# A change to a kernel

A Trainium2 kernel in raw Bass for eight cores. Each change is traced through the code before it is run; then its result is given, and at the end why.

## The inputs

From the reference program:

~~~python
kernel_name = 'mk_adaln_d1_jaxref_2048_691d61'
~~~

The reference program's inputs, by name, type and shape, before any split over the cores:

~~~text
L0_attn_x: float32 [4, 2048, 2048]
L0_attn_Wq: float32 [2048, 2048]
L0_attn_Wk: float32 [2048, 2048]
L0_attn_Wv: float32 [2048, 2048]
L0_attn_Wg: float32 [2048, 48]
L0_attn_Wo: float32 [2048, 2048]
L0_ffn_w_gating: float32 [2, 2048, 8192]
L0_ffn_w_linear: float32 [8192, 2048]
L0_c: float32 [4, 2048]
L0_wmod: float32 [2048, 12288]
~~~

## The kernel

This version passes the check below. Parts that the changes do not touch are left out, as marked.

~~~python
import numpy as np
import ml_dtypes
import concourse.bass as bass
import concourse.mybir as mybir
from concourse.bass_utils import run_bass_kernel_spmd
F32 = mybir.dt.float32
BF16 = mybir.dt.bfloat16
U8 = mybir.dt.uint8
ALU = mybir.AluOpType
AF = mybir.ActivationFunctionType
AX = mybir.AxisListType
BF = ml_dtypes.bfloat16
H, HD, D, NT, OT = 16, 128, 2048, 2048, 1024
NDC = 16
NHC = 64
KAPPA = float(HD) ** -0.5
INVIS = -2097152.0
THR_MIN = -1048576.0
CUR = 4194304.0
KEYOFF = -32768.0
EPS = 1e-5
def _blocks(s):
    own = [2 * j + s for j in range(8)]
    oth = [2 * j for j in range(8)] if s == 1 else [15] + [2 * j - 1 for j in range(1, 8)]
    return own, oth
def _perm_ids(s):
    own, oth = _blocks(s)
    return np.concatenate([np.arange(b * 128, b * 128 + 128) for b in own + oth])
def _consts_for_parity(s):
# ... lines 30 to 35 left out
    c["cosk"] = np.tile(ck, (2, 1)).astype(BF)
# ... lines 37 to 49 left out
    cu = np.zeros((OT, 32), np.float32)
    cu[np.arange(OT), np.arange(OT) // 64] = CUR
    c["curadd"] = np.ascontiguousarray(
        cu.reshape(8, 128, 32).transpose(1, 0, 2).reshape(128, 256)).astype(BF)
# ... lines 54 to 57 left out
    Z = np.zeros((128, 128), np.float32)
    first = np.concatenate([B1, B2 if s == 1 else Z, B1, B2], 1)
    gen = np.concatenate([B1, B2, B1, B2], 1)
    c["swam"] = np.concatenate([first, gen], 1).astype(BF)
    c["tri"] = (KEYOFF * (tk > tq).astype(np.float32)).astype(BF)
    return c
MOD_ORDER = [x for dc in range(16) for x in (16 + dc, dc)] + list(range(32, 96))
def _stage(ins):
    x = np.asarray(ins["L0_attn_x"], dtype=np.float32)
    def f32(n):
        return np.asarray(ins[n], np.float32)
    qkv = np.stack([f32("L0_attn_W" + n).reshape(16, 128, 16, 128) for n in "qkv"])
    wm = f32("L0_wmod").reshape(16, 128, 96, 128)[:, :, MOD_ORDER, :]
    shared = {
# ... lines 72 to 74 left out
        "wg": np.ascontiguousarray(f32("L0_attn_Wg").reshape(16, 128, 48).transpose(1, 0, 2)),
        "wu": np.ascontiguousarray(
            f32("L0_ffn_w_gating").reshape(2, 16, 128, 64, 128).transpose(3, 2, 0, 1, 4)),
        "wl": np.ascontiguousarray(
# ... lines 79 to 83 left out
    for core in range(8):
# ... lines 85 to 89 left out
        m["xoT"] = np.ascontiguousarray(
            x[b][perm[:OT]].T.reshape(16, 128, OT).transpose(1, 0, 2))
        m["cT"] = np.ascontiguousarray(f32("L0_c")[b].reshape(16, 128).T)
        maps.append(m)
    return maps
def _slots():
    out = []
    for g in range(2):
# ... lines 98 to 110 left out
        if g == 1:
            for o in (0, 8):
                for c in range(4):
                    out.append(("D", g, [(o + c, 0, 512, 0)]))
    return out
SLOTS = _slots()
NSL = len(SLOTS)
LAST_OF_G = {max(i for i, s in enumerate(SLOTS) if s[1] == g): g for g in range(2)}
WSEQ = {p: k for k, p in enumerate(i for i, s in enumerate(SLOTS) if s[0] == "W")}
PV_AT = {}
for _p, _s in enumerate(SLOTS):
    PV_AT.setdefault(_p + (3 if _s[0] == "W" else 2), []).append(_p)
G_END = {g: p + 2 for p, g in LAST_OF_G.items()}
N_MM = {"Q": 16, "K": 16, "V": 64}
COST = {"Q": 1.0, "K": 1.0, "V": 0.26}
def _long_tiles(h):
    n = h + 1
    if n == H:
        return []
    return [("Q", n, 0), ("Q", n, 1), ("K", n, 0), ("K", n, 1), ("K", n, 2), ("K", n, 3),
            ("V", n, 0), ("V", n, 1), ("V", n, 2), ("V", n, 3)]
def _small_at(h):
    n = h + 1
    at = {1: [("VC", h, 0)], 11: [("OT", h, 0)]}
    if h < 13:
        at[8] = [("MG", h, 0)]
        at[18] = [("MG", h, 1)]
    if h >= 1:
        at[5] = [("OT", h - 1, 1)]
    if n < H:
        at[16] = [("SC", n, 0)]
        at[20] = [("T", n, 0)]
        at[21] = [("T", n, 1)]
    return at
MG_OF = [("MG", c // 5, 0 if c % 5 < 3 else 1) for c in range(64)]
MG_BLOCKS = {t: [c for c in range(64) if MG_OF[c] == t] for t in MG_OF}
def _pace(h):
    tiles = _long_tiles(h)
    costs = [COST[t[0]] for t in tiles for _ in range(N_MM[t[0]])]
    ends = [int(x) for x in np.cumsum([N_MM[t[0]] for t in tiles])]
    total = sum(costs)
    counts, done_at, i, acc = [], {}, 0, 0.0
    for p in range(NSL):
        n0 = i
        while i < len(costs) and (acc < total * (p + 1) / NSL - 1e-6 or p == NSL - 1):
            acc += costs[i]
            i += 1
        counts.append(i - n0)
        done_at[p] = [t for t, en in zip(tiles, ends) if n0 < en <= i]
    return counts, done_at
PACE = [_pace(h) for h in range(H)]
SMALL = [_small_at(h) for h in range(H)]
START_TILES = [("Q", 0, 0), ("Q", 0, 1), ("K", 0, 0), ("K", 0, 1), ("K", 0, 2), ("K", 0, 3),
               ("V", 0, 0), ("V", 0, 1), ("GT", 0, 0), ("V", 0, 2), ("V", 0, 3),
               ("SC", 0, 0), ("T", 0, 0), ("T", 0, 1)]
PE_ORDER = list(START_TILES)
for _h in range(H):
    for _p in range(NSL):
        PE_ORDER.append(("S", _h, _p))
        PE_ORDER += SMALL[_h].get(_p, [])
        PE_ORDER += PACE[_h][1][_p]
PE_ORDER.append(("OT", H - 1, 1))
F_TILES = [t for t in PE_ORDER if t[0] != "S"]
F_NO = {t: i for i, t in enumerate(F_TILES)}
ACT_KINDS = ("Q", "K", "VC", "OT", "T", "GT", "SC")
DVE_KINDS = ("V", "MG", "SC")
ACT_NO, DVE_NO = {}, {}
for _t in F_TILES:
    if _t[0] in ACT_KINDS:
        ACT_NO[_t] = len(ACT_NO) + 1
    if _t[0] in DVE_KINDS:
        DVE_NO[_t] = len(DVE_NO) + 1
START_BANK = {("K", 0, 0): 0, ("K", 0, 1): 1, ("K", 0, 2): 2, ("K", 0, 3): 3,
              ("Q", 0, 0): 4, ("Q", 0, 1): 5}
F_BANK, F_BEFORE = {}, {}
_kf, _ks, _held = 0, 0, {}
for _t in PE_ORDER:
    if _t in START_BANK:
        F_BANK[_t] = START_BANK[_t]
    elif _t[0] in ("Q", "K", "V"):
        F_BANK[_t] = 6 + _kf % 2
        _kf += 1
    else:
        F_BANK[_t] = 4 + _ks % 2
        _ks += 1
    F_BEFORE[_t] = _held.get(F_BANK[_t])
    _held[F_BANK[_t]] = _t
def _rope_pos(h):
    at = {}
    for p in range(NSL):
        for t in PACE[h][1][p]:
            if t[0] in "QK" and t[2] % 2 == 1:
                at.setdefault(min(p + 2, NSL - 1), []).append(
                    0 if t[0] == "Q" else 1 + t[2] // 2)
    return at
WO_EARLY, WO_FROM = 6, 12
WO_COUNT = [0 if p < WO_FROM else WO_EARLY * 16 * (p - WO_FROM + 1) // (NSL - WO_FROM)
            - WO_EARLY * 16 * (p - WO_FROM) // (NSL - WO_FROM) for p in range(NSL)]
_cum = [sum(WO_COUNT[:p + 1]) for p in range(NSL)]
WO_DONE = {p: [u for u in range(WO_EARLY) if (_cum[p - 1] if p else 0) < 16 * (u + 1) <= _cum[p]]
           for p in range(NSL)}
WO_BANK = [6 + u % 2 if u < 8 else (6, 7, 4, 5)[u % 4] for u in range(32)]
WO_PRIOR = [max([v for v in range(u) if WO_BANK[v] == WO_BANK[u]], default=None) for u in range(32)]
STAT_AT = {}
_v = 0
for _u in range(8, 32):
    STAT_AT[_u] = []
    for _ in range(2):
        if _v <= _u - 2:
            STAT_AT[_u].append(_v)
            _v += 1
STAT_AT[32] = list(range(_v, 32))
UP_ORDER = [(hc, hf) for hf in range(2) for hc in range(3)] + \
           [(hc, hf) for hc in range(3, NHC) for hf in range(2)]
UP_NO = {u: k for k, u in enumerate(UP_ORDER)}
MOD_SLOT = [i % 8 for i in range(32)] + [i % 4 for i in range(64)]
MOD_AFTER = {3: 0, 6: 1, 9: 2, 12: 3, 15: 4}
MOD_VAL, MOD_PRIOR = [], []
_cnt, _lastin = {}, {}
for _i, _s in enumerate(MOD_SLOT):
    _cnt[_s] = _cnt.get(_s, 0) + 16
    MOD_VAL.append(_cnt[_s])
    MOD_PRIOR.append(_lastin.get(_s))
    _lastin[_s] = _i
def build_nc():
    nc = bass.Bass("TRN2", target_bir_lowering=False)
    def din(name, shape, dt=F32):
        return nc.dram_tensor(name, list(shape), dt, kind="ExternalInput").ap()
    xtok = din("xtok", (NT, D))
    xoT = din("xoT", (128, NDC, OT))
    wqkv = din("wqkv", (H, 128, 3, NDC, 128))
    wo = din("wo", (NDC, 128, NDC, 128))
    wg = din("wg", (128, NDC, 48))
    wu = din("wu", (NHC, 128, 2, NDC, 128))
    wl = din("wl", (NDC, 128, NHC, 128))
    wmod = din("wmod", (96, 128, NDC, 128))
    cT = din("cT", (128, 16))
# ... lines 248 to 251 left out
    am_c = din("ameans", (128, 256), BF16)
    cmpadd_c = din("cmpadd", (128, 256), BF16)
    curadd_c = din("curadd", (128, 256), BF16)
    swam_c = din("swam", (128, 1024), BF16)
    tri_c = din("tri", (128, 128), BF16)
    outT = nc.dram_tensor("outT", [D, OT], F32, kind="ExternalOutput").ap()
    x2_dr = nc.dram_tensor("x2_dr", [128, NDC, OT], F32, kind="Internal").ap()
    sem = nc.alloc_semaphore
    c0_ld, c1_ld, wg_ld = sem("c0_ld"), sem("c1_ld"), sem("wg_ld")
    x_ld = [sem(f"x_ld{i}") for i in range(4)]
    wm_ld = [sem(f"wm_ld{i}") for i in range(8)]
    w_ld = [sem(f"w_ld{i}") for i in range(2)]
    sw_ld = [sem(f"sw_ld{i}") for i in range(2)]
    wo_ld = [sem(f"wo_ld{i}") for i in range(NDC)]
    xo_ld = [sem(f"xo_ld{i}") for i in range(NDC)]
    wu_ld = [sem(f"wu_ld{i}") for i in range(3)]
    wl_ld = [sem(f"wl_ld{i}") for i in range(8)]
    x2r_ld = [sem(f"x2r_ld{i}") for i in range(2)]
    out_st = [sem(f"out_st{i}") for i in range(2)]
    x2_st = sem("x2_st")
    silu_e, silu_rdy = sem("silu_e"), sem("silu_rdy")
    dve_ln, st_rdy, act_ln, rs_rdy, nm_rdy = (
        sem("dve_ln"), sem("st_rdy"), sem("act_ln"), sem("rs_rdy"), sem("nm_rdy"))
    xn_rdy, xt_full, xt_evA, xt_evV = sem("xn_rdy"), sem("xt_full"), sem("xt_evA"), sem("xt_evV")
    gm_done, mod_ev, hsc_rdy, gate_e, gate_rdy = (
        sem("gm_done"), sem("mod_ev"), sem("hsc_rdy"), sem("gate_e"), sem("gate_rdy"))
    init_rdy = sem("init_rdy")
    f_full, f_evA, f_evV = sem("f_full"), sem("f_evA"), sem("f_evV")
    s_full, p_rdy, pw_rdy, p_used = sem("s_full"), sem("p_rdy"), sem("pw_rdy"), sem("p_used")
    o_done, cmp_rdy, cmb, cmb_k = sem("o_done"), sem("cmp_rdy"), sem("cmb"), sem("cmb_k")
    rope_mul, rope_done, kc_rdy = sem("rope_mul"), sem("rope_done"), sem("kc_rdy")
    pc_rdy, rank_k, tin_rdy = sem("pc_rdy"), sem("rank_k"), sem("tin_rdy")
    wo_ps, x2_rdy, x2b_rdy, sq_rdy, sq_free = (
        sem("wo_ps"), sem("x2_rdy"), sem("x2b_rdy"), sem("sq_rdy"), sem("sq_free"))
    mod2_k, mod2_rdy, var_k, var_rdy, ln2_a, rstd_rdy, mr_rdy = (
        sem("mod2_k"), sem("mod2_rdy"), sem("var_k"), sem("var_rdy"), sem("ln2_a"),
        sem("rstd_rdy"), sem("mr_rdy"))
    t1_k, t2_rdy, h2_rdy = sem("t1_k"), sem("t2_rdy"), sem("h2_rdy")
    up_ps, gel_rdy, act_rdy = sem("up_ps"), sem("gel_rdy"), sem("act_rdy")
    dn_ps, wl_used, res_rdy = sem("dn_ps"), sem("wl_used"), sem("res_rdy")
    AMAX = 210688
    arena = nc.alloc_sbuf_tensor("ARENA", [128, AMAX], U8)
    PS = nc.alloc_psum_tensor("PS", [128, 8, 512], F32)
    def V_(off, shape, dt):
        per = int(np.prod(shape[1:])) * mybir.dt.size(dt)
        assert off % 32 == 0 and off + per <= AMAX, (off, per)
        ap = arena[0:shape[0], off:off + per].bitcast(dt)
        if len(shape) > 2:
            names = [f"d{i}" for i in range(1, len(shape))]
            ap = ap.rearrange("p (" + " ".join(names) + ") -> p " + " ".join(names),
                              **{n: shape[i + 1] for i, n in enumerate(names)})
        return ap
    A, B, C, DD = 0, 65536, 131072, 163840
    hT = V_(A, [128, NDC, NT], BF16)
    wqkv_sb = V_(B, [128, 2, 3, NDC, 128], BF16)
    K_sb = V_(B + 24576, [128, 2, NT], BF16)
    Q_sb = V_(B + 32768, [128, 2, OT], BF16)
    V_sb = V_(B + 36864, [128, 2, 16, 130], BF16)
    T_sb = V_(B + 45184, [128, 2, OT], BF16)
    raw = V_(B + 49280, [128, 2, 1024], BF16)
    swp = V_(B + 53376, [128, 2, 1024], BF16)
    P_sb = V_(B + 57472, [128, 4, 512], BF16)
    Tin = V_(B + 61568, [128, 8, 128], BF16)
    oT = V_(C, [128, 2, H, 512], BF16)
    cos = V_(DD, [128, NT], BF16)
    sin = V_(DD + 4096, [128, NT], BF16)
    eexp = V_(DD + 8192, [128, NT], BF16)
    ident = V_(DD + 12288, [128, 128], BF16)
    tri = V_(DD + 12544, [128, 128], BF16)
    am = V_(DD + 12800, [128, 256], BF16)
    curadd = V_(DD + 13312, [128, 256], BF16)
    cmpadd = V_(DD + 13824, [128, 256], BF16)
    swam = V_(DD + 14336, [128, 2, 512], BF16)
    SC0 = DD + 32768
    gates = V_(SC0, [128, 8, 48], F32)
    wg_sb = V_(SC0 + 1536, [128, NDC, 48], BF16)
# ... lines 328 to 339 left out
    SM = SC0 + 12800
# ... lines 341 to 345 left out
    silu = V_(SM + 672, [128, 16], BF16)
    mv = V_(SM + 704, [128, 16, 2], F32)
    rstd1 = V_(SM + 832, [128, 16], F32)
    nmr = V_(SM + 896, [128, 16], F32)
    clsc = V_(SM + 960, [128, 48], F32)
    x_sb = V_(C, [128, 4, D], F32)
    bnst = V_(SC0 + 10496, [128, 4, 4, 6], F32)
    XN_OFF = [B + 12288, B + 16384, B + 20480, B + 57472]
    xn = [V_(o, [128, D], BF16) for o in XN_OFF]
    WM_OFF = [DD + 16384 + 4096 * i for i in range(4)] + [B + 45184, B + 28672, B + 49280, B + 53376]
    wm_sb = [V_(o, [128, NDC, 128], BF16) for o in WM_OFF]
    wo_sb = [V_(DD + 16384 + 4096 * dc if dc < 4 else A + 4096 * dc, [128, NDC, 128], BF16)
             for dc in range(NDC)]
    x2 = V_(B, [128, NDC, OT], F32)
    h2 = V_(C, [128, 2, NDC, 512], BF16)
    wu_sb = V_(DD, [128, 3, 2, NDC, 128], BF16)
    t2 = V_(A + 12288, [128, 2, 512], BF16)
    x2b = V_(SC0, [128, 2, 512], BF16)
    sqr = V_(SC0 + 2048, [128, 2, 512], BF16)
    varr = V_(SC0 + 4096, [128, 512], F32)
    rstdr = V_(SC0 + 6144, [128, 512], F32)
    mrr = V_(SC0 + 8192, [128, 512], F32)
    gel = V_(SC0 + 10240, [128, 2, 512], BF16)
    ones = V_(SC0 + 12288, [128, 128], BF16)
    act_lo = V_(A, [128, 32, OT], BF16)
    act_hi = V_(B, [128, 32, OT], BF16)
    WL_OFF = [DD + 24576, DD + 8192, DD + 16384, DD] + [C + 8192 * i for i in range(4)]
    wl_sb = [V_(o, [128, 32, 128], BF16) for o in WL_OFF]
    x2r = V_(SC0, [128, 2, OT], F32)
    def act_at(hc):
        return act_lo[:, hc, :] if hc < 32 else act_hi[:, hc - 32, :]
    def bank(b):
        return PS[:, b, :]
    OALL = PS[:, 0:4, :]
    NF = len(F_TILES)
    def sync_program(e):
        e.dma_start(out=csb, in_=cT).then_inc(c0_ld, 16)
        e.dma_start(out=ident, in_=ident_c).then_inc(c0_ld, 16)
        def load_x(t):
            if t >= 4:
                e.wait_ge(xn_rdy, t - 3)
            e.dma_start(out=x_sb[:, t % 4, :], in_=xtok[t * 128:(t + 1) * 128, :]
                        ).then_inc(x_ld[t % 4], 16)
        for t in range(NDC):
            load_x(t)
        for dst, src in ((cos, cos_c), (sin, sin_c), (eexp, eexp_c), (tri, tri_c), (am, am_c),
                         (cmpadd, cmpadd_c), (curadd, curadd_c),
                         (swam.rearrange("p a n -> p (a n)"), swam_c)):
            e.dma_start(out=dst, in_=src).then_inc(c1_ld, 16)
        def load_xo(dc):
            e.dma_start(out=x2[:, dc, :], in_=xoT[:, dc, :]).then_inc(xo_ld[dc], 16)
        for h in range(H):
            if h == H - 1:
                e.wait_ge(f_full, F_NO[("V", H - 2, 3)] + 1)
                for dc in range(3):
                    load_xo(dc)
            for i in range(3):
                p = 3 * h + i
                second = ("Q", h, 1) if i == 0 else ("K", h, 2 * i - 1)
                e.wait_ge(f_evA, ACT_NO[second])
                if p >= 2:
                    e.wait_ge(rope_done, p - 1)
                e.dma_start(out=swp[0:64, p % 2, :], in_=raw[64:128, p % 2, :]
                            ).then_inc(sw_ld[p % 2], 16)
                e.dma_start(out=swp[64:128, p % 2, :], in_=raw[0:64, p % 2, :]
                            ).then_inc(sw_ld[p % 2], 16)
        e.wait_ge(f_full, F_NO[("V", H - 1, 3)] + 1)
        for dc in range(3, 6):
            load_xo(dc)
        e.wait_ge(f_full, NF)
        for dc in range(6, NDC):
            load_xo(dc)
        for u in range(32):
            hf, dc = u // 16, u % 16
            e.wait_ge(x2_rdy, u + 1)
            e.dma_start(out=x2_dr[:, dc, hf * 512:(hf + 1) * 512],
                        in_=x2[:, dc, hf * 512:(hf + 1) * 512]).then_inc(x2_st, 16)
        e.wait_ge(x2_st, 32 * 16)
        e.wait_ge(h2_rdy, 32)
        outv = outT.rearrange("(c p) t -> p c t", p=128)
        def load_x2r(dc):
            if dc >= 2:
                e.wait_ge(out_st[dc % 2], 16 * (dc // 2))
            e.dma_start(out=x2r[:, dc % 2, :], in_=x2_dr[:, dc, :]).then_inc(x2r_ld[dc % 2], 16)
        load_x2r(0)
        load_x2r(1)
        for dc in range(NDC):
# ... lines 433 to 438 left out
    def gpsimd_program(e):
        def load_mod(c):
            if c >= 36:
                e.wait_ge(f_full, F_NO[MG_OF[c - 36]] + 1)
            elif MOD_PRIOR[c] is not None:
                e.wait_ge(gm_done, MOD_PRIOR[c] + 1)
            e.dma_start(out=wm_sb[MOD_SLOT[c]], in_=wmod[c]).then_inc(wm_ld[MOD_SLOT[c]], 16)
        def load_qkv(h):
            for part in range(3):
                e.dma_start(out=wqkv_sb[:, h % 2, part], in_=wqkv[h, :, part]
                            ).then_inc(w_ld[h % 2], 16)
# ... lines 450 to 460 left out
                load_mod(32 + c)
            if h + 2 < H:
                e.wait_ge(f_full, F_NO[("V", h, 3)] + 1)
                load_qkv(h + 2)
            for c in MG_BLOCKS.get(("MG", h, 1), ()):
                load_mod(32 + c)
        def load_wo(dc):
            e.dma_start(out=wo_sb[dc], in_=wo[dc]).then_inc(wo_ld[dc], 16)
        e.wait_ge(f_full, F_NO[MG_OF[63]] + 1)
        for dc in range(4):
            load_wo(dc)
        e.wait_ge(f_full, F_NO[("V", H - 1, 3)] + 1)
        for dc in range(4, NDC):
            load_wo(dc)
        def load_up(hc):
            e.dma_start(out=wu_sb[:, hc % 3], in_=wu[hc]).then_inc(wu_ld[hc % 3], 16)
        e.wait_ge(rope_done, 3 * H)
        load_up(0)
        e.wait_ge(f_full, NF)
        load_up(1)
        e.wait_ge(wo_ps, 18)
        load_up(2)
        def load_down(u):
            dc, part = u // 2, u % 2
            e.dma_start(out=wl_sb[u % 8], in_=wl[dc, :, part * 32:(part + 1) * 32, :]
                        ).then_inc(wl_ld[u % 8], 16)
        for hc in range(3, NHC):
            e.wait_ge(up_ps, UP_NO[(hc - 3, 1)] + 1)
            load_up(hc)
            if hc == 32:
                e.wait_ge(h2_rdy, 32)
                load_down(0)
        for u in range(1, 4):
            e.wait_ge(up_ps, UP_NO[(60 + u, 1)] + 1)
            load_down(u)
        for u in range(4, 32):
            if u >= 8 and u % 2 == 0:
                e.wait_ge(wl_used, (u - 8) // 2 + 1)
            elif u >= 8:
                e.wait_ge(dn_ps, u - 7)
            load_down(u)
    def tensor_program(e):
        def bank_free(t):
            b = F_BEFORE[t]
            if b is not None and b[0] == "S":
                e.wait_ge(p_rdy, b[1] * NSL + b[2] + 1)
            if b in ACT_NO:
                e.wait_ge(f_evA, ACT_NO[b])
            if b in DVE_NO:
                e.wait_ge(f_evV, DVE_NO[b])
        def proj_tile(t):
            kind, n, i = t
            bank_free(t)
            e.wait_ge(w_ld[n % 2], 48 * (n // 2 + 1))
            part = 0 if kind == "Q" else 1
            for dc in range(NDC):
                mm = e.matmul(bank(F_BANK[t]), wqkv_sb[:, n % 2, part, dc, :],
                              hT[:, dc, i * 512:(i + 1) * 512],
                              start=(dc == 0), stop=(dc == NDC - 1))
                if dc == NDC - 1:
                    mm.then_inc(f_full, 1)
                yield mm
        def v_tile(t):
# ... lines 524 to 526 left out
            for k in range(4):
                c = 4 * i + k
                for dc in range(NDC):
                    mm = e.matmul(bank(F_BANK[t])[:, k * 128:(k + 1) * 128],
                                  hT[:, dc, c * 128:(c + 1) * 128],
                                  wqkv_sb[:, n % 2, 2, dc, :],
                                  start=(dc == 0), stop=(dc == NDC - 1))
                    if k == 3 and dc == NDC - 1:
                        mm.then_inc(f_full, 1)
                    yield mm
        def vc_tile(t):
            h = t[1]
            bank_free(t)
            e.wait_ge(f_evV, DVE_NO[("V", h, 3)])
            for c in range(16):
                mm = e.matmul(bank(F_BANK[t])[:, 0:128], am[:, 30 - 2 * c + 0:158 - 2 * c],
                              V_sb[:, h % 2, c, 0:128], start=(c == 0), stop=(c == 15))
                if c == 15:
                    mm.then_inc(f_full, 1)
                yield mm
        def ot_tile(t):
            _, h, g = t
            bank_free(t)
            for jl in range(4):
                e.wait_ge(cmb, 8 * h + 4 * g + jl + 1)
                mm = e.matmul(bank(F_BANK[t])[:, jl * 128:(jl + 1) * 128],
                              o_sb[:, g, jl, :], ident, start=True, stop=True)
                if jl == 3:
                    mm.then_inc(f_full, 1)
                yield mm
        def sc_tile(t):
            n = t[1]
            bank_free(t)
            e.wait_ge(kc_rdy, 2 * n + 2)
            for j in range(8):
                yield e.matmul(bank(F_BANK[t])[:, j * 32:(j + 1) * 32],
                               Q_sb[:, n % 2, j * 128:(j + 1) * 128], kcmp[:, n % 2, :],
                               start=(j == 0), stop=False)
            yield e.matmul(bank(F_BANK[t])[:, 0:256], ident, cmpadd,
                           start=False, stop=True).then_inc(f_full, 1)
        def t_tile(t):
            _, n, i = t
            bank_free(t)
            e.wait_ge(tin_rdy, 2 * n + 2)
            for k in range(4):
                mm = e.matmul(bank(F_BANK[t])[:, k * 128:(k + 1) * 128],
                              Tin[:, 4 * i + k, :], ident, start=True, stop=True)
                if k == 3:
                    mm.then_inc(f_full, 1)
                yield mm
        def mg_tile(t):
            bank_free(t)
            blocks = MG_BLOCKS[t]
            for k, c in enumerate(blocks):
                e.wait_ge(wm_ld[MOD_SLOT[32 + c]], MOD_VAL[32 + c])
                for dc in range(NDC):
                    mm = e.matmul(bank(F_BANK[t])[:, k:k + 1], wm_sb[MOD_SLOT[32 + c]][:, dc, :],
                                  silu[:, dc:dc + 1], start=(dc == 0), stop=(dc == NDC - 1))
                    if k == len(blocks) - 1 and dc == NDC - 1:
                        mm.then_inc(f_full, 1)
                    yield mm
        def wo_tile(u):
            hf, dc = u // 16, u % 16
            if hf == 0:
                e.wait_ge(wo_ld[dc], 16)
            if u < 2:
                e.wait_ge(f_evV, DVE_NO[("V", H - 1, 3)])
                e.wait_ge(f_evA, ACT_NO[("OT", H - 1, 0)])
            elif WO_PRIOR[u] is not None:
                e.wait_ge(x2_rdy, WO_PRIOR[u] + 1)
            else:
                e.wait_ge(p_rdy, NSL * H)
                e.wait_ge(f_evA, ACT_NO[("OT", H - 1, 1)])
            if u == 16:
                e.wait_ge(f_evA, ACT_NO[("OT", H - 1, 1)])
            for ec in range(NDC):
                mm = e.matmul(bank(WO_BANK[u]), wo_sb[dc][:, ec, :], oT[:, hf, ec, :],
                              start=(ec == 0), stop=(ec == NDC - 1))
                if ec == NDC - 1:
                    mm.then_inc(wo_ps, 1)
                yield mm
        TILE = {"Q": proj_tile, "K": proj_tile, "V": v_tile, "VC": vc_tile, "OT": ot_tile,
                "SC": sc_tile, "T": t_tile, "MG": mg_tile}
        def xt_tile(t):
            e.wait_ge(xn_rdy, t + 1)
            for i in range(4):
                b = 4 * t + i
                if b >= 6 and b % 2 == 0:
                    e.wait_ge(xt_evA, (b - 6) // 2 + 1)
                elif b >= 6:
                    e.wait_ge(xt_evV, (b - 6) // 2 + 1)
                for k in range(4):
# ... lines 619 to 623 left out
        def gemv(dc):
            if dc >= 2:
                e.wait_ge(mod_ev, 2 * (dc - 1))
            for a in range(2):
                c = 2 * dc + a
                e.wait_ge(wm_ld[MOD_SLOT[c]], MOD_VAL[c])
                for kc in range(NDC):
                    mm = e.matmul(bank(6 + dc % 2)[:, a:a + 1], wm_sb[MOD_SLOT[c]][:, kc, :],
                                  silu[:, kc:kc + 1], start=(kc == 0), stop=(kc == NDC - 1))
                mm.then_inc(gm_done, 1)
# ... lines 634 to 642 left out
        for dc in range(NDC):
# ... lines 644 to 648 left out
            for t in START_TILES[0:6]:
                part = 0 if t[0] == "Q" else 1
                mm = e.matmul(bank(F_BANK[t]), wqkv_sb[:, 0, part, dc, :],
                              hT[:, dc, t[2] * 512:(t[2] + 1) * 512],
                              start=(dc == 0), stop=(dc == NDC - 1))
# ... lines 654 to 656 left out
        for t in START_TILES[6:]:
            if t[0] == "GT":
                bank_free(t)
                e.wait_ge(wg_ld, 16)
                for j in range(8):
                    for dc in range(NDC):
                        mm = e.matmul(bank(F_BANK[t])[:, j * 48:(j + 1) * 48],
                                      hT[:, dc, j * 128:(j + 1) * 128], wg_sb[:, dc, :],
                                      start=(dc == 0), stop=(dc == NDC - 1))
                mm.then_inc(f_full, 1)
            elif t[0] == "V":
                for _ in v_tile(t):
                    pass
            elif t[0] == "SC":
                e.wait_ge(c1_ld, 16 * 8)
                for _ in sc_tile(t):
                    pass
            else:
                for _ in t_tile(t):
                    pass
        def scores(h, p):
            kind, g, segs = SLOTS[p]
            gs = h * NSL + p
            if p == 0:
                e.wait_ge(rope_done, 3 * h + 3)
            if kind == "D":
                e.wait_ge(f_evA, ACT_NO[("T", h, g)])
            bank_free(("S", h, p))
            sb = bank(F_BANK[("S", h, p)])
            n = 0
            for (c, q0, wd, c0) in segs:
                qs = slice(g * 512 + q0, g * 512 + q0 + wd)
                mm = e.matmul(sb[:, c0:c0 + wd], K_sb[:, h % 2, c * 128:(c + 1) * 128],
                              Q_sb[:, h % 2, qs], start=(n == 0), stop=(kind == "W" and n == 3))
                n += 1
            if kind == "D":
                for (c, q0, wd, c0) in segs:
                    qs = slice(g * 512 + q0, g * 512 + q0 + wd)
                    diag = c < 8 and c >= 4 * g
                    end = c0 + wd == 512
                    mm = e.matmul(sb[:, c0:c0 + wd], eexp[:, c * 128:(c + 1) * 128],
                                  T_sb[:, h % 2, qs], start=False, stop=end and not diag)
                    if diag:
                        mm = e.matmul(sb[:, c0:c0 + 128], ident, tri, start=False, stop=end)
            mm.then_inc(s_full, 1)
        def pv(h, p):
            kind, g, segs = SLOTS[p]
            gs = h * NSL + p
            grp = 2 * h + g
            if kind == "W":
                e.wait_ge(pw_rdy, 4 * h + WSEQ[p] + 1)
                if p == 0:
                    e.wait_ge(f_evV, DVE_NO[("V", h, 3)])
                    if h == 0:
                        e.wait_ge(init_rdy, 4)
            else:
                e.wait_ge(p_rdy, gs + 1)
            P = P_sb[:, gs % 4, :]
            for (c, q0, wd, c0) in segs:
                for k in range(wd // 128):
                    jl = q0 // 128 + k
                    lhs = P[:, c0 + k * 128:c0 + (k + 1) * 128]
                    if kind == "W":
                        if c < 8 and grp >= 1:
                            e.wait_ge(cmb, 4 * (grp - 1) + jl + 1)
                        mm = e.matmul(bank(jl)[:, 129:258], lhs, V_sb[:, h % 2, c, 0:129],
                                      start=(c < 8), stop=False)
                    else:
                        mm = e.matmul(bank(jl)[:, 0:129], lhs, V_sb[:, h % 2, c, 0:129],
                                      start=False, stop=False)
            mm.then_inc(p_used, 1)
            if p in LAST_OF_G:
                e.wait_ge(f_evA, ACT_NO[("VC", h, 0)])
                for jl in range(4):
                    e.matmul(bank(jl)[:, 258:386],
                             T_sb[:, h % 2, g * 512 + jl * 128:g * 512 + (jl + 1) * 128],
                             vcmp[:, h % 2, :], start=False, stop=True).then_inc(o_done, 1)
        def fillers(h):
            for t in _long_tiles(h):
                for mm in TILE[t[0]](t):
                    yield mm
            if h == H - 1:
                for u in range(WO_EARLY):
                    for mm in wo_tile(u):
                        yield mm
        for h in range(H):
            stream = fillers(h)
            for p in range(NSL):
                scores(h, p)
                if h >= 1:
                    for q in PV_AT.get(NSL + p, ()):
                        pv(h - 1, q)
                for q in PV_AT.get(p, ()):
                    pv(h, q)
                for t in SMALL[h].get(p, ()):
                    for _ in TILE[t[0]](t):
                        pass
                for _ in range(PACE[h][0][p] if h < H - 1 else WO_COUNT[p]):
                    next(stream)
            for _ in stream:
                pass
        for p in range(NSL, NSL + 2):
            for q in PV_AT.get(p, ()):
                pv(H - 1, q)
        for u in range(WO_EARLY, 8):
            for _ in wo_tile(u):
                pass
        for _ in ot_tile(("OT", H - 1, 1)):
            pass
        def stats(u):
            hf, dc = u // 16, u % 16
            e.wait_ge(x2b_rdy, u + 1)
            e.matmul(bank(hf), ones, x2b[:, u % 2, :], start=(dc == 0), stop=(dc == 15))
            e.wait_ge(sq_rdy, u + 1)
            e.matmul(bank(2 + hf), ones, sqr[:, u % 2, :], start=(dc == 0), stop=(dc == 15)
                     ).then_inc(sq_free, 1)
        for u in range(8, 32):
            for _ in wo_tile(u):
                pass
            for v in STAT_AT[u]:
                stats(v)
        for v in STAT_AT[32]:
            stats(v)
        for k, (hc, hf) in enumerate(UP_ORDER):
            e.wait_ge(wu_ld[hc % 3], 16 * (hc // 3 + 1))
            if k == 0:
                e.wait_ge(x2_rdy, 32)
                e.wait_ge(h2_rdy, 16)
            if k == 2:
                e.wait_ge(var_rdy, 2)
            if k == 3:
                e.wait_ge(h2_rdy, 32)
            if k >= 4:
                e.wait_ge(act_rdy, k - 3)
            for proj in range(2):
                for dc in range(NDC):
                    mm = e.matmul(bank(2 * ((k + 2) % 4) + proj), wu_sb[:, hc % 3, proj, dc, :],
                                  h2[:, hf, dc, :], start=(dc == 0), stop=(dc == NDC - 1))
            mm.then_inc(up_ps, 1)
        for u in range(32):
            dc, part = u // 2, u % 2
            e.wait_ge(wl_ld[u % 8], 16 * (u // 8 + 1))
            if u == 0:
                e.wait_ge(act_rdy, 125)
            if u == 1:
                e.wait_ge(act_rdy, 128)
            for hf in range(2):
                if part == 0 and dc >= 4:
                    e.wait_ge(res_rdy, 2 * (dc - 4) + hf + 1)
                for hl in range(32):
                    mm = e.matmul(bank((2 * dc + hf + 4) % 8), wl_sb[u % 8][:, hl, :],
                                  act_at(part * 32 + hl)[:, hf * 512:(hf + 1) * 512],
                                  start=(part == 0 and hl == 0), stop=(part == 1 and hl == 31))
                if part == 1:
                    mm.then_inc(dn_ps, 1)
                elif hf == 1:
                    mm.then_inc(wl_used, 1)
    def scalar_program(e):
        e.wait_ge(c0_ld, 32)
        e.activation(silu1, csb, AF.Exp, scale=-1.0).then_inc(silu_e, 1)
        def xt_out(t):
            for i in (0, 2):
                b = 4 * t + i
                e.wait_ge(xt_full, b + 1)
                e.activation(hT[:, 4 * i:4 * i + 4, t * 128:(t + 1) * 128],
                             bank(b % 6).rearrange("p (c n) -> p c n", c=4), AF.Copy
                             ).then_inc(xt_evA, 1)
# ... lines 824 to 838 left out
        def drain(t):
            kind, n, i = t
            src = bank(F_BANK[t])
            e.wait_ge(f_full, F_NO[t] + 1)
            if kind == "VC":
                e.activation(vcmp[:, n % 2, :], src[:, 0:128], AF.Copy).then_inc(f_evA, 1)
            elif kind in "QK":
                p = 3 * n + (0 if kind == "Q" else 1 + i // 2)
                if p >= 2:
                    e.wait_ge(rope_done, p - 1)
                e.activation(raw[:, p % 2, (i % 2) * 512:(i % 2 + 1) * 512], src, AF.Copy
                             ).then_inc(f_evA, 1)
            elif kind == "OT":
                e.activation(oT[:, i, n, :], src, AF.Copy).then_inc(f_evA, 1)
            elif kind == "SC":
                if n >= 1:
                    e.wait_ge(tin_rdy, 2 * n)
                e.activation(pc.rearrange("p a b -> p (a b)"), src[:, 0:256], AF.Exp,
                             scale=KAPPA / 64.0).then_inc(f_evA, 1)
            elif kind == "T":
                e.activation(T_sb[:, n % 2, i * 512:(i + 1) * 512], src, AF.Copy
                             ).then_inc(f_evA, 1)
            elif kind == "GT":
                e.activation(gates.rearrange("p a b -> p (a b)"), src[:, 0:384], AF.Exp,
                             scale=-1.0).then_inc(f_evA, 1)
        def cmp_out(h, g):
            grp = 2 * h + g
            e.wait_ge(o_done, 4 * grp + 4)
            if grp >= 1:
                e.wait_ge(cmb, 4 * grp)
            e.activation(t_sb, OALL[:, :, 258:386], AF.Copy).then_inc(cmp_rdy, 1)
# ... lines 870 to 872 left out
        for h in range(H):
            for p in range(NSL):
                gs = h * NSL + p
                e.wait_ge(s_full, gs + 1)
                if gs >= 4:
                    e.wait_ge(p_used, gs - 3)
                e.activation(P_sb[:, gs % 4, :], bank(F_BANK[("S", h, p)]), AF.Exp, scale=KAPPA
                             ).then_inc(p_rdy, 1)
                if p == G_END[1] - NSL and h >= 1:
                    cmp_out(h - 1, 1)
# ... lines 883 to 889 left out
        def apply2(k):
            hf, dc = k // 16, k % 16
            e.wait_ge(t2_rdy, k + 1)
            e.activation(h2[:, hf, dc, :], t2[:, k % 2, :], AF.Identity,
                         bias=modv[:, 48 + dc:49 + dc], scale=onepc[:, 16 + dc:17 + dc]
                         ).then_inc(h2_rdy, 1)
        def rstd2(hf):
            e.wait_ge(var_rdy, hf + 1)
            e.activation(varr, varr, AF.Ln, bias=epsv).then_inc(ln2_a, 1)
            e.wait_ge(ln2_a, hf + 1)
            e.activation(rstdr, varr, AF.Exp, scale=-0.5).then_inc(rstd_rdy, 1)
# ... lines 901 to 919 left out
        for k in range(128):
            e.wait_ge(up_ps, k + 1)
            if k >= 2:
                e.wait_ge(act_rdy, k - 1)
            e.activation(gel[:, k % 2, :], bank(2 * ((k + 2) % 4)), AF.Gelu_apprx_tanh
                         ).then_inc(gel_rdy, 1)
    def vector_program(e):
# ... lines 927 to 938 left out
        def stats1(t):
            nonlocal lnk
            e.wait_ge(x_ld[t % 4], 16 * (t // 4 + 1))
            for q in range(4):
                e.bn_stats(out=bnst[:, t % 4, q, :], in_=x_sb[:, t % 4, q * 512:(q + 1) * 512]
                           ).then_inc(dve_ln, 1)
                lnk += 1
            e.wait_ge(dve_ln, lnk)
            e.bn_aggr(out=mv[:, t, :], in_=bnst[:, t % 4]).then_inc(st_rdy, 1)
        def xt_out(t):
            for i in (1, 3):
                b = 4 * t + i
                e.wait_ge(xt_full, b + 1)
                e.tensor_copy(hT[:, 4 * i:4 * i + 4, t * 128:(t + 1) * 128],
                              bank(b % 6).rearrange("p (c n) -> p c n", c=4)
                              ).then_inc(xt_evV, 1)
        def mod_evac(dc):
            e.wait_ge(gm_done, 2 * dc + 2)
            e.tensor_scalar(onepc[:, dc:dc + 1], bank(6 + dc % 2)[:, 0:1], 1.0, None, ALU.add
                            ).then_inc(mod_ev, 1)
            e.tensor_copy(modv[:, dc:dc + 1], bank(6 + dc % 2)[:, 1:2]).then_inc(mod_ev, 1)
# ... lines 960 to 974 left out
        for dc in range(NDC):
# ... lines 976 to 999 left out
        def top8(t):
# ... lines 1001 to 1003 left out
            e.tensor_tensor(rank.rearrange("p a b -> p (a b)"), bank(F_BANK[t])[:, 0:256],
                            curadd, ALU.add).then_inc(f_evV, 1)
            e.wait_ge(f_evV, DVE_NO[t])
            for j in range(8):
                e.max(out=mx[:, j, :], in_=rank[:, j, :]).then_inc(rank_k, 1)
# ... lines 1009 to 1027 left out
        def drain(t):
            kind, n, i = t
            e.wait_ge(f_full, F_NO[t] + 1)
            if kind == "V":
                e.tensor_copy(V_sb[:, n % 2, 4 * i:4 * i + 4, 0:128],
                              bank(F_BANK[t]).rearrange("p (c d) -> p c d", c=4)
                              ).then_inc(f_evV, 1)
            elif kind == "MG":
                blocks = MG_BLOCKS[t]
                e.tensor_copy(modv[:, 32 + blocks[0]:33 + blocks[-1]],
                              bank(F_BANK[t])[:, 0:len(blocks)]).then_inc(f_evV, 1)
            elif kind == "SC":
                top8(t)
        ck = 0
        def combine(h, g):
# ... lines 1043 to 1049 left out
            if h >= 1:
                e.wait_ge(f_full, F_NO[("OT", h - 1, g)] + 1)
            for jl in range(4):
                e.scalar_tensor_tensor(t_sb[:, jl, :], bank(jl)[:, 0:128], cof[:, jl, 0:1],
# ... lines 1054 to 1089 left out
        def residual(u):
            hf, dc = u // 16, u % 16
            if hf == 0:
                e.wait_ge(xo_ld[dc], 16)
            e.wait_ge(wo_ps, u + 1)
            x2u = x2[:, dc, hf * 512:(hf + 1) * 512]
            e.scalar_tensor_tensor(x2u, bank(WO_BANK[u]), modv[:, 32 + dc:33 + dc], x2u,
                                   ALU.mult, ALU.add).then_inc(x2_rdy, 1)
        for h in range(H):
            ropes = _rope_pos(h)
            if h == H - 1:
                e.wait_ge(f_evV, DVE_NO[MG_OF[63]])
                clamp(32)
                clamp(80)
# ... lines 1104 to 1106 left out
            for p in range(NSL):
                gs = h * NSL + p
                if p in WSEQ:
                    e.wait_ge(p_rdy, gs + 1)
                    which = 0 if p == 0 else 1
                    e.tensor_tensor(P_sb[:, gs % 4, :], P_sb[:, gs % 4, :], swam[:, which, :],
# ... lines 1113 to 1127 left out
        def norm2(hf):
            nonlocal vk
            e.wait_ge(sq_free, 16 * hf + 16)
            if hf == 1:
                e.wait_ge(t2_rdy, 16)
            e.tensor_scalar(mrr, bank(hf), 1.0 / D, None, ALU.mult).then_inc(var_k, 1)
            e.wait_ge(var_k, vk + 1)
            e.tensor_tensor(rstdr, mrr, mrr, ALU.mult).then_inc(var_k, 1)
            e.wait_ge(var_k, vk + 2)
            vk += 2
            e.scalar_tensor_tensor(varr, bank(2 + hf), 1.0 / D, rstdr, ALU.mult, ALU.subtract
                                   ).then_inc(var_rdy, 1)
        def norm2b(hf):
            e.wait_ge(rstd_rdy, hf + 1)
            e.tensor_tensor(mrr, mrr, rstdr, ALU.mult).then_inc(mr_rdy, 1)
            e.wait_ge(mr_rdy, hf + 1)
        def apply2(k):
            hf, dc = k // 16, k % 16
            if k >= 2:
                e.wait_ge(h2_rdy, k - 1)
            e.tensor_tensor(t2[:, k % 2, :], x2[:, dc, hf * 512:(hf + 1) * 512], rstdr, ALU.mult
                            ).then_inc(t1_k, 1)
            e.wait_ge(t1_k, k + 1)
            e.tensor_tensor(t2[:, k % 2, :], t2[:, k % 2, :], mrr, ALU.subtract
                            ).then_inc(t2_rdy, 1)
# ... lines 1153 to 1167 left out
        for k, (hc, hf) in enumerate(UP_ORDER):
# ... lines 1169 to 1173 left out
        for dc in range(NDC):
# ... lines 1175 to 1183 left out
        def _(eng):
            sync_program(eng)
        @blk.gpsimd
        def _(eng):
            gpsimd_program(eng)
        @blk.tensor
        def _(eng):
            tensor_program(eng)
        @blk.vector
        def _(eng):
            vector_program(eng)
        @blk.scalar
        def _(eng):
            scalar_program(eng)
    return nc
def kernel(**inputs):
    maps = _stage(inputs)
    nc = build_nc()
    res = run_bass_kernel_spmd(nc, maps, core_ids=list(range(8)))
    out = np.zeros((4, NT, D), np.float32)
    for core in range(8):
        b, s = core // 2, core % 2
        own = _perm_ids(s)[0:OT]
        oTv = np.asarray(res.results[core]["outT"])
        out[b, own] = oTv.T
    return out
~~~

## The check

Each version is built for the chip and then run in the instruction-level simulator with its race detector on. The run must end, and the outputs must be finite and agree with the reference within bounds. A version can fail by a data race, a semaphore race, a deadlock, NaN or inf, wrong values, a read of memory that it has not written, or a refusal by the build. The simulator fills memory that was never written with NaN and refuses most reads of bytes that still belong to an earlier tile.

## Change 1, to the kernel above

~~~diff
--- before.py
+++ after.py
@@ -123,15 +123,19 @@
 G_END = {g: p + 2 for p, g in LAST_OF_G.items()}
 N_MM = {"Q": 16, "K": 16, "V": 64}
 COST = {"Q": 1.0, "K": 1.0, "V": 0.26}
+LATE_V = [("V", H - 1, 1), ("V", H - 1, 3)]
+LATE_SLOTS = 6
 def _long_tiles(h):
     n = h + 1
     if n == H:
-        return []
-    return [("Q", n, 0), ("Q", n, 1), ("K", n, 0), ("K", n, 1), ("K", n, 2), ("K", n, 3),
-            ("V", n, 0), ("V", n, 1), ("V", n, 2), ("V", n, 3)]
+        return LATE_V
+    qk = [("Q", n, 0), ("Q", n, 1), ("K", n, 0), ("K", n, 1), ("K", n, 2), ("K", n, 3)]
+    if n == H - 1:
+        return qk + [("V", n, 0), ("V", n, 2)]
+    return qk + [("V", n, 0), ("V", n, 1), ("V", n, 2), ("V", n, 3)]
 def _small_at(h):
     n = h + 1
-    at = {1: [("VC", h, 0)], 11: [("OT", h, 0)]}
+    at = {1 if h < H - 1 else LATE_SLOTS: [("VC", h, 0)], 11: [("OT", h, 0)]}
     if h < 13:
         at[8] = [("MG", h, 0)]
         at[18] = [("MG", h, 1)]
@@ -149,10 +153,13 @@
     costs = [COST[t[0]] for t in tiles for _ in range(N_MM[t[0]])]
     ends = [int(x) for x in np.cumsum([N_MM[t[0]] for t in tiles])]
     total = sum(costs)
+    if h == H - 2:
+        total += sum(COST[t[0]] * N_MM[t[0]] for t in LATE_V)
+    nsl = NSL if h < H - 1 else LATE_SLOTS
     counts, done_at, i, acc = [], {}, 0, 0.0
     for p in range(NSL):
         n0 = i
-        while i < len(costs) and (acc < total * (p + 1) / NSL - 1e-6 or p == NSL - 1):
+        while i < len(costs) and (acc < total * (p + 1) / nsl - 1e-6 or p >= nsl - 1):
             acc += costs[i]
             i += 1
         counts.append(i - n0)
@@ -209,7 +216,8 @@
 _cum = [sum(WO_COUNT[:p + 1]) for p in range(NSL)]
 WO_DONE = {p: [u for u in range(WO_EARLY) if (_cum[p - 1] if p else 0) < 16 * (u + 1) <= _cum[p]]
            for p in range(NSL)}
-WO_BANK = [6 + u % 2 if u < 8 else (6, 7, 4, 5)[u % 4] for u in range(32)]
+_ot = F_BANK[("OT", H - 1, 1)]
+WO_BANK = [6 + u % 2 if u < 8 else (9 - _ot, _ot, 6, 7)[u % 4] for u in range(32)]
 WO_PRIOR = [max([v for v in range(u) if WO_BANK[v] == WO_BANK[u]], default=None) for u in range(32)]
 STAT_AT = {}
 _v = 0
@@ -220,8 +228,8 @@
             STAT_AT[_u].append(_v)
             _v += 1
 STAT_AT[32] = list(range(_v, 32))
-UP_ORDER = [(hc, hf) for hf in range(2) for hc in range(3)] + \
-           [(hc, hf) for hc in range(3, NHC) for hf in range(2)]
+UP_ORDER = [(hc, hf) for hf in range(2) for hc in range(4)] + \
+           [(hc, hf) for hc in range(4, NHC) for hf in range(2)]
 UP_NO = {u: k for k, u in enumerate(UP_ORDER)}
 MOD_SLOT = [i % 8 for i in range(32)] + [i % 4 for i in range(64)]
 MOD_AFTER = {3: 0, 6: 1, 9: 2, 12: 3, 15: 4}
@@ -264,7 +272,7 @@
     sw_ld = [sem(f"sw_ld{i}") for i in range(2)]
     wo_ld = [sem(f"wo_ld{i}") for i in range(NDC)]
     xo_ld = [sem(f"xo_ld{i}") for i in range(NDC)]
-    wu_ld = [sem(f"wu_ld{i}") for i in range(3)]
+    wu_ld = [sem(f"wu_ld{i}") for i in range(4)]
     wl_ld = [sem(f"wl_ld{i}") for i in range(8)]
     x2r_ld = [sem(f"x2r_ld{i}") for i in range(2)]
     out_st = [sem(f"out_st{i}") for i in range(2)]
@@ -358,7 +366,7 @@
              for dc in range(NDC)]
     x2 = V_(B, [128, NDC, OT], F32)
     h2 = V_(C, [128, 2, NDC, 512], BF16)
-    wu_sb = V_(DD, [128, 3, 2, NDC, 128], BF16)
+    wu_sb = V_(DD, [128, 4, 2, NDC, 128], BF16)
     t2 = V_(A + 12288, [128, 2, 512], BF16)
     x2b = V_(SC0, [128, 2, 512], BF16)
     sqr = V_(SC0 + 2048, [128, 2, 512], BF16)
@@ -369,7 +377,7 @@
     ones = V_(SC0 + 12288, [128, 128], BF16)
     act_lo = V_(A, [128, 32, OT], BF16)
     act_hi = V_(B, [128, 32, OT], BF16)
-    WL_OFF = [DD + 24576, DD + 8192, DD + 16384, DD] + [C + 8192 * i for i in range(4)]
+    WL_OFF = [DD + 8192 * i for i in range(4)] + [C + 8192 * i for i in range(4)]
     wl_sb = [V_(o, [128, 32, 128], BF16) for o in WL_OFF]
     x2r = V_(SC0, [128, 2, OT], F32)
     def act_at(hc):
@@ -412,8 +420,13 @@
         e.wait_ge(f_full, F_NO[("V", H - 1, 3)] + 1)
         for dc in range(3, 6):
             load_xo(dc)
+        e.wait_ge(s_full, NSL * (H - 1))
+        load_xo(6)
+        e.wait_ge(s_full, NSL * H)
+        load_xo(7)
+        load_xo(8)
         e.wait_ge(f_full, NF)
-        for dc in range(6, NDC):
+        for dc in range(9, NDC):
             load_xo(dc)
         for u in range(32):
             hf, dc = u // 16, u % 16
@@ -473,24 +486,23 @@
         for dc in range(4, NDC):
             load_wo(dc)
         def load_up(hc):
-            e.dma_start(out=wu_sb[:, hc % 3], in_=wu[hc]).then_inc(wu_ld[hc % 3], 16)
+            e.dma_start(out=wu_sb[:, hc % 4], in_=wu[hc]).then_inc(wu_ld[hc % 4], 16)
         e.wait_ge(rope_done, 3 * H)
         load_up(0)
         e.wait_ge(f_full, NF)
         load_up(1)
         e.wait_ge(wo_ps, 18)
         load_up(2)
+        e.wait_ge(wo_ps, 20)
+        load_up(3)
         def load_down(u):
             dc, part = u // 2, u % 2
             e.dma_start(out=wl_sb[u % 8], in_=wl[dc, :, part * 32:(part + 1) * 32, :]
                         ).then_inc(wl_ld[u % 8], 16)
-        for hc in range(3, NHC):
-            e.wait_ge(up_ps, UP_NO[(hc - 3, 1)] + 1)
+        for hc in range(4, NHC):
+            e.wait_ge(up_ps, UP_NO[(hc - 4, 1)] + 1)
             load_up(hc)
-            if hc == 32:
-                e.wait_ge(h2_rdy, 32)
-                load_down(0)
-        for u in range(1, 4):
+        for u in range(4):
             e.wait_ge(up_ps, UP_NO[(60 + u, 1)] + 1)
             load_down(u)
         for u in range(4, 32):
@@ -594,8 +606,9 @@
                 e.wait_ge(f_evA, ACT_NO[("OT", H - 1, 0)])
             elif WO_PRIOR[u] is not None:
                 e.wait_ge(x2_rdy, WO_PRIOR[u] + 1)
+            elif u == 8:
+                e.wait_ge(p_rdy, NSL * H)
             else:
-                e.wait_ge(p_rdy, NSL * H)
                 e.wait_ge(f_evA, ACT_NO[("OT", H - 1, 1)])
             if u == 16:
                 e.wait_ge(f_evA, ACT_NO[("OT", H - 1, 1)])
@@ -706,9 +719,11 @@
             if kind == "W":
                 e.wait_ge(pw_rdy, 4 * h + WSEQ[p] + 1)
                 if p == 0:
-                    e.wait_ge(f_evV, DVE_NO[("V", h, 3)])
+                    e.wait_ge(f_evV, DVE_NO[("V", h, 3 if h < H - 1 else 2)])
                     if h == 0:
                         e.wait_ge(init_rdy, 4)
+                elif g == 1 and h == H - 1:
+                    e.wait_ge(f_evV, DVE_NO[("V", h, 3)])
             else:
                 e.wait_ge(p_rdy, gs + 1)
             P = P_sb[:, gs % 4, :]
@@ -751,7 +766,7 @@
                 for t in SMALL[h].get(p, ()):
                     for _ in TILE[t[0]](t):
                         pass
-                for _ in range(PACE[h][0][p] if h < H - 1 else WO_COUNT[p]):
+                for _ in range(PACE[h][0][p] + (WO_COUNT[p] if h == H - 1 else 0)):
                     next(stream)
             for _ in stream:
                 pass
@@ -778,19 +793,19 @@
         for v in STAT_AT[32]:
             stats(v)
         for k, (hc, hf) in enumerate(UP_ORDER):
-            e.wait_ge(wu_ld[hc % 3], 16 * (hc // 3 + 1))
+            e.wait_ge(wu_ld[hc % 4], 16 * (hc // 4 + 1))
             if k == 0:
                 e.wait_ge(x2_rdy, 32)
                 e.wait_ge(h2_rdy, 16)
             if k == 2:
                 e.wait_ge(var_rdy, 2)
-            if k == 3:
+            if k == 4:
                 e.wait_ge(h2_rdy, 32)
             if k >= 4:
                 e.wait_ge(act_rdy, k - 3)
             for proj in range(2):
                 for dc in range(NDC):
-                    mm = e.matmul(bank(2 * ((k + 2) % 4) + proj), wu_sb[:, hc % 3, proj, dc, :],
+                    mm = e.matmul(bank(2 * ((k + 2) % 4) + proj), wu_sb[:, hc % 4, proj, dc, :],
                                   h2[:, hf, dc, :], start=(dc == 0), stop=(dc == NDC - 1))
             mm.then_inc(up_ps, 1)
         for u in range(32):
~~~

### Trace

1. Hunks in order.
 - `LATE_V`, `LATE_SLOTS`, `_long_tiles`: V tiles 1 and 3 of head 15 move from h=14 to h=15.
 - `_small_at`: VC of head 15 moves from slot 1 to slot 6.
 - `_pace`: h=14 keeps its old total; h=15 spreads 128 matmuls over 6 slots.
 - `WO_BANK`: `(9 - _ot, _ot, 6, 7)` from u=8.
 - `UP_ORDER`, `wu_ld`, `wu_sb`: four weight slots, at DD..DD+32768.
 - `WL_OFF[0:4]` become DD+8192*i.
 - sync: `load_xo(6)`, `(7)`, `(8)` move earlier, behind `s_full`.
 - gpsimd: loads modulo 4, `load_up(3)` behind `wo_ps` 20, `load_down(0)` moved to the end.
 - `wo_tile`: u=8 waits `p_rdy`, u=9 waits `f_evA`.
 - `pv`: waits for head 15 split; stream pacing; up loop modulo 4, `h2_rdy` 32 at k=4.

2. Pacing. At h=14 the total is 6·16 + 4·64·0.26 = 162.56, as before, so the Q and K tiles and rope positions do not move; V0 and V2 end once cost 129.28 is issued. At h=15 the total is 33.28, so about 22 matmuls per slot: V1 ends in slot 2, V3 in slot 5 through `p >= nsl-1`. `next(stream)` is called 128 times by slot 5, then `WO_COUNT` takes the 96 Wo matmuls from slot 12. The generator holds 128+96 items, so it cannot run dry.

3. Banks of the late tiles. `_kf` counts 4 V tiles for head 0, then 10 per head. V(15,0) has _kf = 4+140+6 = 150, bank 6; V2 bank 7; V1 bank 6; V3 bank 7. `F_BEFORE` gives V1 after V0 and V3 after V2, and `bank_free` waits on `f_evV` for each. Wo u=0 and u=1 wait for `DVE_NO[("V", H - 1, 3)]`, the later of the late tiles, so both banks are evacuated. Closed by that wait.

4. Is V read by `pv` too early? Head 15 slot 0 now waits only for V tile 2. V0 and V2 fill chunks 0..3 and 8..11. The segment list of group 0 is partly left out (`_slots`). From `_blocks`, own j has predecessor 8+j (except own 0 for s=0, which has none), so queries 0..3 need no chunks but 0..3 and 8..11 under causality. The visible tail, which gives g=1 additional full-width chunks c and 8+c for c in 0..3, agrees with that. Group 1 W slots wait for V(15,3). W must open its group, because `start=(c < 8)` clears the bits of the bank that the D matmuls then write with `start=False`; the Trainium skill's PSUM page says such a clear covers the whole 2 KiB bank. So the W wait precedes every group 1 D read.

5. VC and deadlock. VC(15) at slot 6 waits for V(15,3), whose last matmul is in slot 5, earlier on PE. Vector needs only the masks of early slots, `combine(14,1)` and f_full to reach that drain; none needs VC(15). The exact slot number is not printed, but two W slots plus ten widths totalling 2560 columns make about seven slots, so the last is 6 and its pv is at slot 8, after VC. S(15,8) follows VC in the shared bank and waits for its ACT drain, which scalar does after the exp of slot 6. Do the drain loops (lines left out in both engines) handle V tiles at h=15? Those loops are unseen; `PACE[15][1]` existed before with empty lists per slot, and nothing printed excludes h=15. `_rope_pos(15)` ignores V tiles.

6. Counters. VC and OT(14,1) swap order on ACT: the dictionaries are rebuilt from `PE_ORDER`, with OT(14,1) at slot 5 and VC at 6. On PE, SMALL precedes PACE in both the list and the loop, so `F_NO` matches `f_full`.

7. hT and wqkv lifetime. V(15,3) is still the last reader of hT and of weight slot 1. `load_wo(4..)` over A+16384 and `load_xo(3..5)` over B+12288 wait for its `f_full`. PE matmuls complete in program order by the tensor engine page, so V1 is covered. `load_xo(0..2)` use weight slot 0, finished with V(14,3), unchanged.

8. New x2 loads; each dc is 4096 bytes from B. dc 6 is B+24576..28672, K_sb slot 0, head 14. Its last score is number 15·NSL, and the wait is `s_full, NSL * (H - 1)`. Rope of head 15 writes slot 1. dc 7 is K_sb slot 1 and dc 8 is both Q_sb slots (B+32768..36864); both wait `s_full, NSL * H`. SC(15), the other Q_sb reader, runs at h=14. The K writes and key compression precede through `rope_done` and `kc_rdy`, on which PE has waited. Each DMA has its own `xo_ld`. Closed.

9. Wo banks. The last shared-bank tiles are S(15,NSL-2), S(15,NSL-1), OT(15,1), as SMALL[15] ends at slot 11. So OT holds `_ot` and the last score holds 9-`_ot`. u=8 writes 9-`_ot` after `p_rdy` NSL·H: evacuated. u=9 writes `_ot` after ACT has drained OT(15,1), which PE issues before u=8. u=10 has prior u=6 in bank 6 and waits x2_rdy 7; u=11 has prior 7. u=12 has prior 8. `u == 16` keeps its oT wait. No bank is met by PE and a reader at once.

10. Up weights. One slot is 2·16·128·2 = 8192 bytes; slot 3 is DD+24576..32768, ending at SC0. It covers wo_sb[2] and wo_sb[3], last read by u=18 and u=19; `wo_ps` 20 follows both. Slot 2 covers wo_sb[0..1], guarded by 18. Slot 1 covers ident and the masks, guarded by f_full NF. For hc=4 the wait is UP_NO[(0,1)]+1 = 5; hf=1 follows hf=0, so both uses are done. For hc=63 it is UP_NO[(59,1)]+1 = 120. `wu_ld[hc % 4]` reaches 16·(hc//4+1) with one load in flight per semaphore.

11. Up order. k=3 is now (3,0): it needs h2_rdy 16 only, and banks 2 and 3, freed by `var_rdy` 2 at k=2. k=4 is (0,1) with h2_rdy 32 and act_rdy 1, reusing banks 4 and 5 of k=0. Scalar and vector finish the second normalisation without anything from the up loop. Vector's activation loop iterates the same `UP_ORDER`; its body is left out, but hc 0..3 lie in A..A+8192, below t2 at A+12288. hc=32 keeps k=64, so act_hi timing over x2 is unchanged.

12. Down weights. u=0..3 go to wu slots 0..3 after UP_NO[(60+u,1)]+1, and (60+u)%4 = u, so each slot's last reader is done. u=4..7 over h2 come after up_ps 128. u=8 waits wl_used 1 and u=9 waits dn_ps 2, as their slots need. Dropping the early `load_down(0)` loses its `h2_rdy` wait, but PE passed it at k=4. u=0 on PE still waits `wl_ld[0]` 16 and act_rdy 125, and the load depends only on up_ps, so no cycle forms.

13. Weighing. No fault was found. The riskiest access is the group 0 read of V_sb with tiles 1 and 3 missing, closed by the group 1 W wait on V(15,3) together with chunk causality; the next is slot 3 of wu_sb, closed by `e.wait_ge(wo_ps, 20)`. The remaining doubt lies in the unprinted drain loops and slot list. The forecast is a pass.

Verdict before the run: it passes the check (chance of passing: 88 in 100).

### Result

The version passed the check.

## Why change 1 passed

A near version deadlocked:

~~~text
DeadlockException: Deadlock detected!
simulate(): machine quiescent with 5 timeline(s) still parked — deadlock:
  Core 0: PE waits for DVE, DVE waits for PE.
  Core 0: PE is stuck at I-13171 (EventSemaphore, just before kernel.py:572): kc_rdy (Sem198) is 31 and must be >= 32. DVE I-22779 (TensorReduce, kernel.py:1009) would add 1, but comes 31 instructions after I-22748, where DVE is stuck.
  Core 0: DVE is stuck at I-22748 (EventSemaphore, just before kernel.py:1017): f_full (Sem185) is 271 and must be >= 272. PE I-13180 (Matmult, kernel.py:575) would add 1, but comes 9 instructions after I-13171, where PE is stuck; 11 more instructions would add to it.
[cut]
~~~

From that version to this one:

~~~diff
--- before.py
+++ after.py
@@ -154,4 +154,6 @@
     ends = [int(x) for x in np.cumsum([N_MM[t[0]] for t in tiles])]
     total = sum(costs)
+    if h == H - 2:
+        total += sum(COST[t[0]] * N_MM[t[0]] for t in LATE_V)
     nsl = NSL if h < H - 1 else LATE_SLOTS
     counts, done_at, i, acc = [], {}, 0, 0.0
~~~

What the near version broke is head 14's pacing. `sc_tile` for n=15 sits in slot 16 and waits `kc_rdy` for 2·15+2 = 32; the message has the 32nd count come from a DVE reduce, which by the pairing in `_rope_pos` belongs to K tiles 2 and 3 of head 15 (the rope body is unprinted). In code order `SMALL` precedes `PACE` inside a slot.

NSL is 22 by the causal reconstruction of the slots (`_slots` is partly unprinted). With `total += sum(...)` the total is 162.56, about 7.39 per slot: ("K", 15, 3) ends in slot 12 and `_rope_pos` puts its rope at 14, before SC. Without the line the total is 129.28, about 5.88 per slot: that tile ends in slot 16, after SC, and its rope goes to 18.

The message fits. 263 filler tiles precede head 14's loop; VC, two OT, two Q and three K tiles make 271. So the 272nd is SC itself, nine instructions after the stuck wait (eight score matmuls, then the `cmpadd` one). PE waits for `kc_rdy` 32. DVE waits at SC's drain for `f_full` 272, while the reduce that would add to `kc_rdy` stands 31 instructions later. The rule comes from code and message: each engine is stuck in front of the instruction the other needs.

On a chip. No chip run of this version is shown, and a pass in the simulator leaves that open.

The trace in hindsight. The forecast was right. No step's conclusion proved false. One detail of step 5 is off: causality gives group 0 four widths in each half (512, 384, 256 and 128), so eight and not "ten widths"; their total of 2560 and the seven slots stand. Step 2 decided it: with 162.56 kept at h=14, "the Q and K tiles and rope positions do not move". It did not go on to say what a later K tile would meet, namely SC at slot 16 with `kc_rdy` 32. Step 4 rested partly on the unprinted part of `_slots`, step 5 on that and on the unprinted drain loops, and step 8 on the unprinted rope body. The pass settles for the checker that the late V tiles are drained at h=15 and that group 0 reads no missing V chunk.

To carry over. When tiles are removed from a paced filler stream, recompute the slot in which each remaining tile ends and compare it with the fixed slot of every consumer, such as SC here, that waits on work derived from it. Keep the position within a slot in that comparison, since the consumer may be issued before that slot's paced work.
